# A change to a kernel

A Trainium2 kernel in raw Bass. Each change is traced through the code before it is run; then its result is given, and at the end why.

## The inputs

The reference program's inputs, by name, type and shape:

~~~text
L0_attn_x: float32 [2, 1024, 128]
L0_attn_Wq: float32 [128, 128]
L0_attn_Wk: float32 [128, 128]
L0_attn_Wv: float32 [128, 128]
L0_attn_q_gamma: float32 [8]
L0_attn_q_beta: float32 [8]
L0_attn_k_gamma: float32 [8]
L0_attn_k_beta: float32 [8]
L0_attn_Wo: float32 [128, 128]
L0_attn_bo: float32 [128]
L0_ffn_gate_w: float32 [16, 128]
L0_ffn_gate_b: float32 [16]
L0_ffn_We1: float32 [16, 128, 64]
L0_ffn_be1: float32 [16, 64]
L0_ffn_We2: float32 [16, 64, 128]
L0_ffn_be2: float32 [16, 128]
L0_ffn_We3: float32 [16, 128, 64]
L0_ffn_be3: float32 [16, 64]
L0_ffn_ws1: float32 [128, 128]
L0_ffn_bs1: float32 [128]
L0_ffn_ws2: float32 [128, 128]
L0_ffn_bs2: float32 [128]
L0_ffn_ws3: float32 [128, 128]
L0_ffn_bs3: float32 [128]
~~~

## The kernel

This version passes the check below. Parts that the changes do not touch are left out, as marked.

~~~python
from contextlib import ExitStack
import numpy as np
import concourse.bass as bass
from concourse import mybir
F32 = mybir.dt.float32
BF16 = mybir.dt.bfloat16
I32 = mybir.dt.int32
ALU = mybir.AluOpType
ACT = mybir.ActivationFunctionType
AX = mybir.AxisListType
P = 128
B, S, D = 2, 1024, 128
H, HD = 16, 8
E, INTER, NGRP = 16, 64, 4
CH = 512
NX = B * S // CH
TPC = CH // P
KT = S // P
G = 4
NG = H // G
NA = NX * NG
PAIRS = E // 2
UNITS = PAIRS + 1
BIAS_STEP = 1
SCALE = float(HD) ** -0.5
# ... lines 26 to 31 left out
VC = HD + 1
MASKED = -1e30
RSQRT_SEED = 0x5F3759DF
TWO_ONES = float(np.array([0x3F803F80], np.uint32).view(np.float32)[0])
P_RING, V_RING, T_RING = 6, 4, 9
ACC_BANK, Y_BANK = 7, 6
Y_LAST = "y_leave"
PAIR_BANKS = {"scores": ((0, 1), (2, 3)), "max": ((4, 5), (2, 3), (0, 1))}
SINGLE_BANKS = (6, 5, 4, 3, 2)
# ... lines 41 to 46 stand in the diff
    out.append(([[(m, 4 * c + 1, 0, 384, 128), (m, 4 * c + 3, 384, 128, 384)] for m in range(2)], (slice(0, 4, 3), slice(4, 8, 3))))
    out.append(([[(m, 4 * c + 2, 256 * m, 256, 256) for m in range(2)]], (slice(0, 8, 2),)))
    return out
def max_units_of(c):
    units = [("full", qt, [m], CH) for qt in range(TPC) for m in range(2)] if c else []
    units += [("diag", qt, [0, 1], P * (qt + 1)) for qt in range(2)]
    return units + [("diag", qt, [m], P * (qt + 1)) for qt in range(2, TPC) for m in range(2)]
def split_of(a):
    return "mneg_dve" if a < SPLIT_ON_DVE else "mneg"
def chunk_of(kind, arg):
    if kind in ("qkv", "qkv_read"):
        return arg // TPC
    return arg if kind in NUDGED else None
def unit(n):
    return (n - 1) % UNITS
FILLS_READ = {"weights": ("weights_read", "act"), "weights2": ("weights2_read", "act"), "xT": ("xT_read", "act"),
              "qkv": ("qkv_read", "act"), "wcenter": ("wcenter_read", "act"), "qkv0": ("v_read", "values"), "qT": ("qT_rest", "dve"), "kT": ("kT_rest", "dve"),
              "mturn": ("mcopy", "act"), "oT": ("oT_read", "dve"), "onT": ("onT_read", "act"),
              "proj": ("proj_read", "dve"), "x2T": ("x2T_read", "act"), "gate": ("gate_read", "dve"),
              "cT": ("cT_read", "act"), "moeV": ("moe_v", "act"), "moeU": ("moe_a", "experts"), "yturn": ("final", "dve"), "max": ("maxred", "maxima"), "scores": ("exp", "exps")}
READS = {stage: reader for stage, reader in FILLS_READ.values()}
LENGTHS = {
# ... lines 69 to 75 left out
    "dve": {"stats": 1.7, "norm0": 1.75, "norm": 3.4, "tables": 1.9, "consts": .4, "halved": .1, "products": 1.0,
            "headsum0": .38, "headsum": 1.6, "headrstd": 3.1, "rope_q": 1.7, "rope_k": 1.7, "kT_low_dve": .6,
            "qT_rest": 1.1, "kT_rest": 1.1, "maxred": .6, "oT_read": .55,
            "proj_read": .6, "norm2": 3.5, "gate_read": .45, "route1": 1.8, "route2": 3.25, "route3": 3.45, "mmin": .2,
            "mneg_dve": .4, "moe_a": .68, "moe_h_dve": .62, "final": .65},
    "pool": {"ones": .3, "xbo": 1.25, "join": .75, "rstd_pool": 6.0, "rope_pool": 6.7, "rope_join": 4.3, "mneg": .5,
             "tables_pool": 2.8, "qT_low": 1.12, "kT_low": 1.12, "mask": .55, "moe_g": 1.24, "moe_h": 1.24},
# ... lines 83 to 87 left out
LOCKING = {"tables_pool": .2, "rope_pool": 1.1, "rope_join": 1.1, "rstd_pool": .6, "mneg": .1, "qT_low": 1.1, "kT_low": 1.1, "moe_g": 1.1, "moe_h": 1.1, "xbo": 1.2}
LOCKED = ("moe_h_dve", "rope_q", "rope_k", "norm", "norm2", "headrstd", "route1", "route2", "route3")
READY_AT = {"weights": 4.5, "weights2": 4.5, "stats": 4.3, "xT": 4.6, "tables": 4.8, "qT_low": 6.0, "xbo": 9.0,
            ("norm", 1): 24.0, ("xT", 1): 20.0, ("xT", 2): 44.0, ("norm", 2): 44.0, ("xT", 3): 90.0, ("norm", 3): 90.0, ("xbo", 2): 60.0, ("xbo", 3): 100.0}
NUDGED = ("xT", "xT_read", "norm", "headsum", "rstd_pool", "rope_pool", "rope_join", "qT", "kT", "qT_lead", "kT_lead",
          "qT_rest", "kT_rest", "qT_low", "kT_low", "xbo", "norm2", "norm2_apply", "onT", "proj", "proj_read", "gate", "gate_read",
# ... lines 94 to 96 left out
def bank_options(kind):
    if kind in PAIR_BANKS:
# ... lines 99 to 109 stand in the diff
        assert (kind, arg) not in needs
        needs[kind, arg] = [q for q in after if q is not None]
        urgency[kind, arg] = key
    def stacked_last(x, which):
        return ("stack" if (x, which) != (0, 1) else "stack_act", (x, which, 2))
    def old(kind, arg, ok):
        return (kind, arg) if ok else None
# ... lines 117 to 122 left out
    add("tables", 0, -60)
    add("tables_pool", 0, -15, ("tables", 0))
    add("consts", 0, -20, ("tables", 0))
    add("halved", 0, -2, ("norm", 2))
    add("ones", 0, -40)
    add("ones", 1, -39)
    def window(lo, hi, what):
        return {stage: lo + n * (hi - lo) / len(what) for n, stage in enumerate(what)}
    for x in range(NX):
        lo, hi = PREP_WINDOWS[x]
        tiles = range(TPC * x, TPC * x + TPC)
        names = ["xT", "xT_read", "norm"] if x else ["xT", "xT_read", "stats"]
        names += [n for t in tiles for n in ((("qkv", t), ("qkv_read", t)) if x else (("qkv0", t), ("square", t), ("products", t), ("join", t), ("headsum0", t)))]
        names += (["headsum", *ROPE_OF[x]] if x else ["headrstd", "rope_q", "rope_k"]) + ["qT", "qT_lead", "qT_rest", "kT", "kT_lead", "kT_rest"]
        names += (["qT_low", "kT_low"] if x else ["kT_low_dve", "qT_low", "norm0"] + [("v_read", t) for t in tiles]) + ["xbo"]
        at = window(lo, hi, names)
        p = x - 1
        valued = [("v_read" if t < TPC else "qkv_read", t) for t in tiles]
        add("xT", x, at["xT"], old("qkv" if x > 1 else "qkv0", TPC * x - 1, x))
        add("xT_read", x, at["xT_read"], ("xT", x))
        if x:
            add("norm", x, at["norm"], ("norm" if x > 1 else "norm0", x - 1), old("headsum", x - 2, x >= 3), ("headrstd", 0) if x == 2 else None,
# ... lines 145 to 155 stand in the diff
                add("qkv0", t, at["qkv0", t], ("xT_read", 0), ("wcenter_read", 0), old("qkv0", t - 1, t))
                add("square", t, at["square", t], ("qkv0", t))
                add("products", t, at["products", t], ("square", t), ("tables", 0))
                add("join", t, at["join", t], ("products", t))
                add("headsum0", t, at["headsum0", t], ("square", t))
                add("v_read", t, at["v_read", t], ("square", t), ("products", t), ("norm0", 0), ("ones", 0), old("v_read", t - 1, t))
            add("headrstd", 0, at["headrstd"], ("stats", 0), *[("headsum0", t) for t in tiles])
# ... lines 163 to 169 stand in the diff
            add(k + "T_rest", x, at[k + "T_rest"], (k + "T_lead", x))
            low = "kT_low_dve" if (x, w) == (0, 1) else k + "T_low"
            add(low, x, at[low], (k + "T_rest", x), old("qT_low", x, w and x))
            stack = "stack" if (x, w) != (0, 1) else "stack_act"
            add(stack, (x, w, 0), at[k + "T_lead"], (k + "T_lead", x),
                ("scores", banks[burst_end[first[NG * (x - 1)] - 1]]) if x >= 2 and w == 0 else None,
                old("stack", (x, 0, 2), w and x))
            add(stack, (x, w, 1), at[k + "T_rest"], (k + "T_rest", x), (stack, (x, w, 0)))
            add(stack, (x, w, 2), at[low], (low, x), (stack, (x, w, 1)))
# ... lines 179 to 193 stand in the diff
    for n, (s, i) in enumerate(banks):
# ... lines 195 to 201 stand in the diff
            add("mask", (s, i), s + i / 2, ("exp", (s, i)))
        if n == burst_end[s]:
            add("pv", s, s + PV_LAG, old("pv", s - 1, s), ("exp", (s, i)), old("v_read", TPC - 1, s == 0),
                *[("mask", (s, j)) for j in range(i + 1) if masked],
                old("leave", a - 1, k == 0 and a))
            if s + 1 == first[a + 1]:
                add("leave", a, s + 1, ("pv", s), old("oT", a - 1, a))
                add("oT", a, s + 1, ("leave", a))
                add("oT_read", a, s + 1, ("oT", a), old("onT", a // NG - 1, a >= NG and a % NG == 0), old("oT_read", a - 1, a))
    for x in range(NX):
        lo, hi = EPILOGUE_WINDOWS[x]
        names = ("onT onT_read proj proj_read norm2 norm2_apply x2T x2T_read gate gate_read gate_exp route1 route2 route3 "
                 "cT cT_read cstore").split()
        at = window(lo, hi, names)
        chain = {"onT": [("oT_read", NG * x + NG - 1)], "proj": [("weights2_read", 0)], "proj_read": [("xbo", x)],
                 "norm2": [old("norm2_apply", x - 1, x)], "norm2_apply": [old("x2T", x - 1, x)], "x2T_read": [old("moeU", (x - 2, UNITS - 1), x >= 2)],
                 "cT_read": [old("cstore", x - 1, x), old("moe_y", (x - 1, BIAS_STEP), x), ("halved", 0)],
                 }
        for n, name in enumerate(names):
            add(name, x, at[name], old(names[n - 1], x, n), *chain.get(name, []))
        add("cload", x, at["cstore"], ("cstore", x), old(WEIGHT_OF[x - 1], (x - 1, UNITS - 1), x))
        lo, hi = MOE_WINDOWS[x]
        for n in range(UNITS):
            key = lo + n * (hi - lo) / UNITS
            g = UNITS * x + n
            def back(kind, d):
                return old(kind, divmod(g - d, UNITS), g >= d)
            weighted = WEIGHT_OF[x] if n else "moe_g"
            add("moeV", (x, n), key, ("x2T_read", x), back("moeU", 1))
            add("moe_v", (x, n), key, ("halved", 0), ("moeV", (x, n)), back("moe_g", V_RING), back("moe_t", 1))
            add("moeU", (x, n), key, ("moeV", (x, n)))
            add("moe_t", (x, n), key, ("moeU", (x, n)), ("moe_v", (x, n)), back("moe_y", T_RING))
            add("moe_a", (x, n), key, ("moe_t", (x, n)), back("moe_a", 1))
            add("moe_g", (x, n), key, ("moe_a", (x, n)), back("moe_g", 1))
            if n:
                add(WEIGHT_OF[x], (x, n), key, ("moe_g", (x, n)), ("cload", x), old(WEIGHT_OF[x], (x, n - 1), n > 1))
            add("moe_y", (x, n), key, (weighted, (x, n)), back("moe_y", 1),
                old("y_leave", x - 1, n == 0 and x), old("cT_read", x, n == BIAS_STEP))
        add("y_leave", x, hi, ("moe_y", (x, UNITS - 1)), old("yturn", x - 1, x))
        add("yturn", x, hi, ("y_leave", x))
        add("final", x, hi, ("yturn", x))
        add("store", x, hi, ("final", x))
    for kind, arg in urgency:
# ... lines 245 to 255 stand in the diff
            return (1.35, .9, .45)[arg[2]]
# ... lines 257 to 263 stand in the diff
    for stage, after in needs.items():
        missing[stage] = len(after)
# ... lines 266 to 274 left out
    unread, pending = {}, {reader: [] for _, reader in FILLS_READ.values()}
    def is_free(bank, now):
        return bank not in unread and bank_free[bank] <= now
    def banks_for(kind, arg, now):
        if kind in FILLS_READ:
            return next((banks for banks in bank_options(kind) if all(is_free(q, now) for q in banks)), None)
# ... lines 281 to 286 left out
        for engine in LENGTHS:
# ... lines 288 to 347 left out
PREP_WINDOWS = ((-282.3, -241.5), (-192.9, -118.6), (269.8, 447.0), (500.9, 602.6))
EPILOGUE_WINDOWS = ((-268.0, -266.3), (-631.0, -532.6), (262.1, 401.0), (76.9, 130.6))
MOE_WINDOWS = ((52.4, 357.9), (166.5, 310.2), (303.6, 553.6), (401.9, 560.1))
# ... lines 351 to 433 left out
SPLIT_ON_DVE = NG
ROPE_OF = ((),) + (("rstd_pool", "rope_pool", "rope_join"),) * 3
MAX_WINDOWS = ((-426.8, -188.6), (-155.7, -69.0), (189.1, 416.2), (251.0, 464.3), (-462.2, -423.6), (7.8, 14.5), (28.4, 110.8),
 (-69.1, 119.7), (-103.7, 198.3), (-78.2, 218.9), (146.6, 167.7), (9.9, 134.8), (-395.5, 3.6), (42.8, 217.5),
 (164.4, 286.8), (175.8, 226.6))
# ... lines 439 to 445 stand in the diff
FILL = {key: n for n, key in enumerate(FILLS)}
FILL_BANK = list(FILL_BANKS.values())
LAST_SCORES = {a: ("scores", max(q for q in BANK_LIST if BURSTS[q[0]][0] == a)) for a in range(NA)}
POS = {stage: n for n, stage in enumerate(SCHEDULE)}
# ... lines 450 to 457 stand in the diff
            return ctx.enter_context(nc.sbuf_tensor(name, shape, dt))
        def sem(name):
            return ctx.enter_context(nc.semaphore(name))
        psum = ctx.enter_context(nc.psum_tensor("psum", [P, 8, 512], F32))
# ... lines 462 to 471 stand in the diff
        rowb = sb("rowb", [P, 4 * HD + P + E])
        gb = rowb[:, 0:4 * HD].rearrange("p (n d) -> p n d", d=HD)
        bo_b = rowb[:, 4 * HD:4 * HD + P]
        gate_bb = rowb[:, 4 * HD + P:]
        gb_rot = sb("gb_rot", [P, 4, HD])
        g_cos = sb("g_cos", [P, 2, TPC, 2, 2, HD])
        g_sin = sb("g_sin", [P, 2, TPC, 2, 2, HD])
        g_add = sb("g_add", [P, 2, TPC, 2, 2, HD])
# ... lines 480 to 485 left out
        b2 = sb("b2", [E + 1, P])
        xs = sb("xs", [P, NX, TPC, P])
        xnT = sb("xnT", [P, CH])
        stats = sb("stats", [P, TPC, 6])
# ... lines 490 to 496 left out
        qk = sb("qk", [P, TPC, 2, 2, HD, H // 2])
        sq = sb("sq", [P, TPC, 2, 2, H // 2, HD])
# ... lines 499 to 505 left out
        v_ones = sb("v_ones", [P, B, KT, H, VC])
        mx_full = sb("mx_full", [P, 2, TPC, 2, 2])
        mx_diag = sb("mx_diag", [P, 2, TPC, 2, 2])
# ... lines 509 to 530 left out
        ld_x = [sem(f"ld_x{i}") for i in range(NX)]
# ... lines 532 to 539 left out
        stacked = [sem(f"stacked{i}") for i in range(NX)]
        maxrow_in = [sem(f"maxrow_in{i}") for i in range(2)]
        stored = sem("stored")
        work_full = sem("work_full")
# ... lines 544 to 555 left out
        masked = sem("masked")
        pool_chain = sem("pool_chain")
# ... lines 558 to 563 left out
        consts = sem("consts")
        tables_ready = sem("tables_ready")
        sums_ready = sem("sums_ready")
        min_ready = sem("min_ready")
        chain = sem("chain")
        max_free = sem("max_free")
# ... lines 570 to 589 left out
        def rows(par):
            return slice(ROWS * par, ROWS * (par + 1))
        def turned(kind, arg):
            return FILL[kind, arg] + 1
        def tables_of(engine, c, chained):
            def affine(m, w, i):
                return m[:, 2 * w + i, :].unsqueeze(1).unsqueeze(1).broadcast_to([P, TPC, 2, HD])
            cos, sin = [rope[:, TPC * c:TPC * c + TPC, i, :].unsqueeze(2).broadcast_to([P, TPC, 2, HD]) for i in range(2)]
            for w in range(2):
                engine.tensor_tensor(g_cos[:, c, :, w, :, :], cos, affine(gb, w, 0), ALU.mult)
                engine.tensor_tensor(g_sin[:, c, :, w, :, :], sin, affine(gb_rot, w, 0), ALU.mult)
                engine.tensor_tensor(g_add[:, c, :, w, :, :], cos, affine(gb, w, 1), ALU.mult)
                last = engine.tensor_tensor(g_tmp[:, c, :, w, :, :], sin, affine(gb_rot, w, 1), ALU.mult)
            chained(last)
            return engine.tensor_tensor(g_add[:, c, :, :, :, :], g_add[:, c, :, :, :, :], g_tmp[:, c, :, :, :, :], ALU.add)
        def flat(m):
            return m[:, :, :, :, :, :].rearrange("p t w r a b -> p (t w r a) b")
        def heads(m):
            return m[:, :, :, :, :, :].rearrange("p t w r d m -> p (t w r) d m")
        def table(g, c):
            return g[:, c, :, :, :, :].rearrange("p t w r d -> p (t w r d)").unsqueeze(2).broadcast_to(
                [P, TPC * 4 * HD, H // 2])
        def rope_products(engine, x, chained):
# ... lines 613 to 627 stand in the diff
            if n == 1:
                engine.wait_ge(ld_combine, 32 * (x + 1))
            engine.wait_ge(gate_done, UNITS * x + n + 1)
# ... lines 631 to 637 stand in the diff
                if which == 0 and x >= 2:
                    engine.wait_ge(work_full, turned(*LAST_SCORES[NG * (x - 1) - 1]))
# ... lines 640 to 650 left out
            for t in [t for t, p in enumerate(terms) if p == part]:
                engine.dma_start(dst[t::HD], parts[:, which, part, :]).then_inc(done, 16)
        def split_maxima(engine, a, chained):
            m = mx_diag[:, a % 2, :, :, :]
            if a >= 1:
                engine.wait_ge(work_full, turned("mturn", a - 1))
            hi, lo = [negmax[:, :, :, r, :] for r in range(2)]
            chained(engine.tensor_copy(hi, m))
            engine.tensor_tensor(lo, m, hi, ALU.subtract).then_inc(neg_ready, 1)
# ... lines 660 to 663 left out
        def _(sp):
            sp.dma_start(mats[:, :, :], c_mats).then_inc(ld_attn, 16)
            sp.dma_start(rowb[:, :], vectors.partition_broadcast(P)).then_inc(ld_tabs, 16)
            sp.dma_start(tabs[:, :], c_tabs).then_inc(ld_tabs, 16)
            sp.dma_start(xs[:, 1, :, :], x_v[1]).then_inc(ld_x[1], 16)
# ... lines 669 to 671 left out
            for i in range(2, NX):
                sp.dma_start(xs[:, i, :, :], x_v[i]).then_inc(ld_x[i], 16)
            for kind, arg in SCHEDULE:
                if kind == "stack":
# ... lines 676 to 682 stand in the diff
                                     maxT[4 * par:4 * par + 4, arg % 2, :]).then_inc(maxrow_in[arg % 2], 16)
                elif kind == "cstore":
                    x = arg
                    sp.wait_ge(work_read_act, frees("act", turned("cT", x)))
                    sp.dma_start(combine_dram[x], combT[0:E, :]).then_inc(st_combine, 16)
# ... lines 688 to 696 left out
                elif kind == "store":
                    sp.wait_ge(work_read_dve, frees("dve", turned("yturn", arg)))
                    sp.dma_start(out_v[arg], xs[:, arg, :, :]).then_inc(stored, 16)
            sp.wait_ge(stored, 16 * NX)
        @block.tensor
        def _(pe):
            reads = {"act": work_read_act, "dve": work_read_dve, "experts": u_read, "maxima": max_free, "exps": exp_done,
# ... lines 704 to 716 left out
            def weights():
# ... lines 718 to 721 left out
                pe.transpose(w[:, 2 * P:3 * P], w_raw[:, 2, :], ident).then_inc(work_full, 1)
# ... lines 723 to 726 left out
            def weights2():
                w = fill("weights2", 0)
                pe.wait_ge(ld_gate, 16)
                pe.transpose(w[:, 0:P], w_raw[:, 3, :], ident)
                pe.transpose(w[:, P:P + E], gate_raw, mats[0:E, 0, 0:E]).then_inc(work_full, 1)
            def turn(kind, arg, src, tiles=TPC):
                w = fill(kind, arg)
                for t in range(tiles):
                    last = pe.transpose(w[:, t * P:(t + 1) * P], src(t), ident)
                last.then_inc(work_full, 1)
            def qkv(tile):
                x, t = tile // TPC, tile % TPC
                w = fill("qkv" if x else "qkv0", tile)
                if tile == 0:
                    pe.wait_ge(work_read_act, frees("act", turned("wcenter", 0)))
                pe.wait_ge(work_read_act, frees("act", turned("xT", x)))
                pe.matmul(w[:, 0:3 * P], xnT[:, t * P:(t + 1) * P], w_qkv[:, :], start=True, stop=True
# ... lines 744 to 750 stand in the diff
                w = wpair("max", (a, u))
                nm = len(pairs)
# ... lines 753 to 767 stand in the diff
                pe.wait_ge(neg_ready, a + 1)
                wb = w.bitcast(BF16)
                for qt in range(TPC):
                    src = negmax[:, qt, :, :, :].rearrange("p a r m -> p (a r m)")
                    last = pe.transpose(wb[0:8, qt * P:(qt + 1) * P], src, ident_bf[:, :])
                last.then_inc(work_full, 1)
# ... lines 774 to 780 stand in the diff
                    pe.wait_ge(maxrow_in[a % 2], 32 * (a // 2 + 1))
                for m, kt, col, cols, q0 in bursts_of(c)[k][0][i]:
                    for par in range(2):
                        last = pe.matmul(w[:, par, col:col + cols], k_st[rows(par), b, 2 * g + m, kt * P:(kt + 1) * P],
                                         q_st[rows(par), x % 2, 2 * g + m, q0:q0 + cols],
                                         start=True, stop=True)
                last.then_inc(work_full, 1)
# ... lines 788 to 794 stand in the diff
                    pe.wait_ge(values_read, TPC)
                if MASKS_TO[s]:
                    pe.wait_ge(masked, MASKS_TO[s])
                if k == 0 and a >= 1:
                    pe.wait_ge(o_ready, a)
                todo = [(kt, 2 * m + par, BANKS[s, i], col, cols, q0) for i, pieces in enumerate(bursts_of(c)[k][0])
                        for m, kt, col, cols, q0 in pieces for par in range(2)]
                for kt, j, n, col, cols, q0 in sorted(todo):
                    last = pe.matmul(acc[32 * j:32 * j + VC, q0:q0 + cols], v_ones[:, b, kt, G * g + j, :],
                                     probs[:, n % P_RING, j % 2, col:col + cols], start=(kt == 0),
                                     stop=(k == len(bursts_of(c)) - 1), tile_position=(0, 32 * j),
                                     skip_group_check=True)
# ... lines 807 to 835 left out
            def moe_sum(x, n):
# ... lines 837 to 843 left out
                last = pe.matmul(y, w2[:, unit(n), :], mh[:, at % T_RING, :], start=(n == 0), stop=(n == UNITS - 1),
                                 skip_group_check=True)
# ... lines 846 to 849 left out
            for kind, arg in SCHEDULE:
# ... lines 851 to 881 left out
                elif kind == "onT":
                    pe.wait_ge(work_read_dve, frees("dve", turned("oT", NG * arg + NG - 1)))
# ... lines 884 to 901 left out
        def _(act):
            act.dma_start(xs[:, 0, :, :], x_v[0]).then_inc(ld_x[0], 16)
            act.dma_start(w_raw[:, :, :], w_attn).then_inc(ld_attn, 16)
            def exp(s, i):
                n = BANKS[s, i]
                act.wait_ge(work_full, turned("scores", (s, i)))
                if n >= P_RING:
                    old = next(q for q in range(len(BURSTS)) if BANKS_TO[q] > n - P_RING)
                    act.wait_ge(pv_done, old + 1)
                act.activation(probs[:, n % P_RING, :, :], wpair("scores", (s, i)), ACT.Exp,
                               scale=SCALE).then_inc(exp_done, 1)
            def keep(kind, arg, dst, cols):
                act.wait_ge(work_full, turned(kind, arg))
# ... lines 915 to 921 stand in the diff
                    act.wait_ge(roped_ready, x - 1)
                else:
                    act.wait_ge(first_sums, TPC)
                both = w[:, 0:2 * P].rearrange("p (n d m) -> p n d m", n=4, d=HD)
                act.copy(qk[:, t, :, :, :, :].rearrange("p w r d m -> p (w r) d m"), both)
                act.activation(sq[:, t, :, :, :, :].rearrange("p w r m d -> p (w r) d m"), both, ACT.Square)
                if t == 0:
                    act.wait_ge(v_set, b + 1)
# ... lines 930 to 936 stand in the diff
                if t == 0:
                    act.wait_ge(v_set, 1)
# ... lines 939 to 942 left out
            def first_squares(t):
                act.wait_ge(work_full, turned("qkv0", t))
                both = wbank("qkv0", t)[:, 0:2 * P].rearrange("p (n d m) -> p n d m", n=4, d=HD)
                act.activation(sq[:, t, :, :, :, :].rearrange("p w r m d -> p (w r) d m"), both, ACT.Square
                               ).then_inc(squared, 1)
            def leading_part(kind, x):
                which = int(kind == "kT")
# ... lines 950 to 953 left out
            def moe_linear(x, n):
                at = UNITS * x + n
                act.wait_ge(work_full, turned("moeV", (x, n)))
                if at == 0:
                    act.wait_ge(consts, 2)
# ... lines 959 to 982 left out
            def leave(a):
                act.wait_ge(pv_done, max(s for s, (q, _) in enumerate(BURSTS) if q == a) + 1)
# ... lines 985 to 987 left out
            for kind, arg in SCHEDULE:
# ... lines 989 to 1016 left out
                elif kind == "cT_read":
                    act.wait_ge(work_full, turned("cT", arg))
                    if arg == 0:
                        act.wait_ge(consts, 2)
# ... lines 1021 to 1023 left out
                    act.copy(combT[0:E, :], wbank("cT", arg)[0:E, :]).then_inc(work_read_act, 1)
# ... lines 1025 to 1027 left out
                elif kind == "mcopy":
                    act.wait_ge(work_full, turned("mturn", arg))
                    if arg >= 2:
                        act.wait_ge(maxrow_in[arg % 2], 32 * (arg // 2))
                    act.copy(maxT[:, arg % 2, :], wbank("mturn", arg).bitcast(BF16)[0:8, 0:CH]).then_inc(work_read_act, 1)
# ... lines 1033 to 1042 left out
        def _(pool):
# ... lines 1044 to 1048 left out
            def head_rstd(x):
# ... lines 1050 to 1062 left out
                link(pool.tensor_scalar(h, h, SCALED ** -2, None, ALU.mult))
                link(pool.tensor_scalar(t, h, -10.0 / 3.0, None, ALU.add))
                link(pool.tensor_tensor(t, t, h, ALU.mult))
# ... lines 1066 to 1074 stand in the diff
            def lower_parts(kind, x):
                which = int(kind == "kT")
# ... lines 1077 to 1082 left out
            for kind, arg in SCHEDULE:
                if kind == "ones":
                    if arg:
                        blank_keys(arg)
                    pool.memset(v_ones[:, arg, :, :, HD:VC], 1.0).then_inc(v_set, 1)
# ... lines 1088 to 1091 left out
                elif kind == "xbo":
                    if arg == 0:
                        pool.wait_ge(ld_tabs, 16 * N_TABS)
                    pool.wait_ge(work_full, turned("xT", arg))
                    pool.wait_ge(norm_ready, arg + 1)
                    pool.tensor_tensor(xs[:, arg, :, :], xs[:, arg, :, :],
                                       bo_b.unsqueeze(1).broadcast_to([P, TPC, P]), ALU.add
                                       ).then_inc(xbo_ready, 1)
                elif kind == "tables_pool":
                    pool.wait_ge(tables_ready, 1)
                    link(tables_of(pool, 1, link))
                elif kind == "rstd_pool":
# ... lines 1104 to 1109 stand in the diff
                elif kind == "mneg":
                    max_split(arg)
                elif kind in ("qT_low", "kT_low"):
                    lower_parts(kind[:2], arg)
# ... lines 1114 to 1120 stand in the diff
                        v = w[:, q, :]
                        last = pool.affine_select(out=v, in_=v, compare_op=ALU.is_ge, fill=0.0, base=0,
                                                  pattern=[[0, v.shape[1]], [1, P]], channel_multiplier=-1)
                    last.then_inc(masked, 1)
# ... lines 1125 to 1133 left out
        def _(dve):
# ... lines 1135 to 1175 left out
            def head_sums(x):
                dve.wait_ge(work_read_act, frees("act", turned("qkv", TPC * x + TPC - 1)))
# ... lines 1178 to 1180 left out
            def first_products(t):
# ... lines 1182 to 1187 left out
                dst = roped[:, t, :, :, :, :].rearrange("p w r d m -> p (w r) d m")
                sin = g_sin[:, 0, t, :, :, :].rearrange("p w r d -> p (w r) d")
# ... lines 1190 to 1194 left out
            def first_head_sums(t):
                dve.wait_ge(squared, t + 1)
                n = 2 * H
                dve.tensor_reduce(ssum[:, n * t:n * t + n], sq[:, t, :, :, :, :].rearrange("p w r m d -> p (w r m) d"),
                                  AX.X, ALU.add).then_inc(first_sums, 1)
# ... lines 1200 to 1203 left out
            def first_rope(w):
                dve.wait_ge(joined, TPC)
                r = hrstd[:, :].rearrange("p (t n m) -> p t n m", t=TPC, m=H // 2)
                for par in range(2):
                    s = roped[:, :, w, par, :, :]
                    last = dve.tensor_tensor(s, s, r[:, :, 2 * w + par, :].unsqueeze(2).broadcast_to(
                        [P, TPC, HD, H // 2]), ALU.mult)
                link(last)
                for par in range(2):
                    s = roped[:, :, w, par, :, :]
                    last = dve.tensor_tensor(s, s, g_add[:, 0, :, w, par, :].unsqueeze(3).broadcast_to(
                        [P, TPC, HD, H // 2]), ALU.add)
                last.then_inc(first_roped, 1)
            def remainder(kind, x):
                which = int(kind == "kT")
# ... lines 1219 to 1226 left out
                dve.tensor_copy(parts[:, which, 1, :], resid[:, which, :]).then_inc(part_mid, 1)
            def first_lower_part():
# ... lines 1229 to 1250 stand in the diff
                if g == 0 and a:
                    dve.wait_ge(work_full, turned("onT", a // NG - 1))
                w = wbank("oT", a).rearrange("p (t j v) -> p t j v", t=TPC, j=G)
                r = rden[:, a % 2, :, :, :]
                link(dve.reciprocal(r, w[:, :, :, HD:HD + 1]))
                dst = o_norm[:, :, G * HD * g:G * HD * (g + 1)].rearrange("p t (j d) -> p t j d", j=G)
                last = dve.tensor_tensor(dst, w[:, :, :, 0:HD], r.broadcast_to([P, TPC, G, HD]), ALU.mult)
                last.then_inc(work_read_dve, 1)
            def two_largest(v, ranks, width, t, small, out_mask):
                link(dve.tensor_reduce(small[0], v, AX.X, ALU.max))
                for turn in range(2):
                    link(dve.tensor_tensor(t[0], v if turn == 0 else t[2], wide(small[0], width), ALU.is_equal))
                    link(dve.tensor_tensor(t[0], t[0], ranks, ALU.mult))
                    link(dve.tensor_reduce(small[1], t[0], AX.X, ALU.max))
                    link(dve.tensor_tensor(t[1 + 2 * turn], t[0], wide(small[1], width), ALU.is_equal))
                    if turn == 0:
                        link(dve.scalar_tensor_tensor(out=t[2], in0=t[1], scalar=3 * MASKED, in1=v,
                                                      op0=ALU.mult, op1=ALU.add))
                        link(dve.tensor_reduce(small[0], t[2], AX.X, ALU.max))
# ... lines 1270 to 1291 left out
            def route2(x):
# ... lines 1293 to 1296 left out
                link(dve.tensor_tensor(grouped(lg[:, 4, :, :]), grouped(lg[:, 3, :, :]), wide(per[0], E // NGRP), ALU.mult))
                link(dve.tensor_tensor(grouped(lg[:, 5, :, :]), grouped(lg[:, 4, :, :]), wide(per[1], E // NGRP), ALU.add))
            def route3(x):
                two_largest(lg[:, 5, :, :], rank.unsqueeze(1).broadcast_to([P, TPC, E]), E,
# ... lines 1301 to 1308 left out
            def tables():
# ... lines 1310 to 1312 left out
                tables_of(dve, 0, link).then_inc(tables_ready, 1)
# ... lines 1314 to 1316 left out
            for kind, arg in SCHEDULE:
                if kind == "tables":
# ... lines 1319 to 1325 stand in the diff
                    dve.tensor_scalar(b3h[:, :], b3, 0.5, None, ALU.mult)
                    dve.tensor_scalar(b1h[:, :], b1, 0.5, None, ALU.mult).then_inc(consts, 1)
                elif kind == "stats":
# ... lines 1329 to 1332 left out
                elif kind == "norm":
# ... lines 1334 to 1336 left out
                    elif arg == 3:
                        dve.wait_ge(work_read_act, frees("act", turned("qkv", TPC * arg - TPC - 1)))
# ... lines 1339 to 1355 left out
                elif kind == "mneg_dve":
                    dve.wait_ge(max_free, MAXES[arg, len(max_units_of(0)) - 1] + 1)
# ... lines 1358 to 1377 left out
                elif kind == "mmin":
                    m = mx_diag[:, arg % 2, :, :, :]
                    dve.wait_ge(max_free, MAXES[arg, len(max_units_of(1)) - 1] + 1)
                    dve.tensor_tensor(m, m, mx_full[:, arg % 2, :, :, :], ALU.min).then_inc(min_ready, 1)
# ... lines 1382 to 1390 left out
def shape_constants():
    f = np.float32
    ident = np.eye(P, dtype=f)
    center = (ident - np.kron(np.eye(H, dtype=f), np.full((HD, HD), 1.0 / HD, f))).astype(f)
    by_parity = np.arange(P).reshape(H // 2, 2, HD).transpose(1, 2, 0).reshape(-1)
# ... lines 1396 to 1402 stand in the diff
    sin[:, 0:HD // 2] *= -1
    rope = np.stack([cos, sin], axis=1).reshape(KT, P, 2 * HD).transpose(1, 0, 2).reshape(P, -1)
    rank = np.broadcast_to(np.arange(E, 0, -1, dtype=f), (P, E))
    return {"c_mats": np.stack([ident, center, whole_mean], axis=1), "c_tabs": np.concatenate([causal, rope, rank], axis=1)}
def laid_out(attn, ffn):
    def by_pair(w):
        return w.reshape(PAIRS, P, -1).transpose(1, 0, 2).reshape(P, -1)
    up = [np.concatenate([ffn["We" + n].transpose(1, 0, 2).reshape(D, -1), ffn["ws" + n]], axis=1) for n in "13"]
    down = np.concatenate([by_pair(ffn["We2"]), ffn["ws2"]], axis=1)
    bias = [np.concatenate([by_pair(ffn["be" + n]), ffn["bs" + n][:, None]], axis=1) for n in "13"]
    return {"x": attn["x"], "w_attn": np.stack([attn["W" + n] for n in "qkvo"], axis=1), "gate_w": ffn["gate_w"],
            "vectors": np.concatenate([attn[n] for n in ("q_gamma", "q_beta", "k_gamma", "k_beta", "bo")] + [ffn["gate_b"]]),
            "w_moe": np.concatenate(up + [down] + bias, axis=1),
            "b_moe": np.concatenate([ffn["be2"], ffn["bs2"][None]], axis=0)}
def kernel(**inputs):
# ... lines 1418 to 1420 left out
    attn, ffn = [{n[len(head):]: np.asarray(a) for n, a in inputs.items() if n.startswith(head)} for head in ("L0_attn_", "L0_ffn_")]
# ... lines 1422 to 1431 left out
~~~

## The check

Each version is built for the chip and then run in the instruction-level simulator with its race detector on. The run must end, and the outputs must be finite and agree with the reference within bounds. A version can fail by a data race, a semaphore race, a deadlock, NaN or inf, wrong values, a read of memory that it has not written, or a refusal by the build. The simulator fills memory that was never written with NaN and refuses most reads of bytes that still belong to an earlier tile.

## Change 1, to the kernel above

~~~diff
--- before.py
+++ after.py
@@ -41,6 +41,12 @@
 SCALED = .375
 NEWTON = SCALED * (1 + 8.8e-4)
 MOE_COLS = 3 * UNITS * P
+def seq_of(x):
+    return x % B
+def half_of(x):
+    return x // B
+def keys_of(x):
+    return [y for y in range(x + 1) if seq_of(y) == seq_of(x)]
 def bursts_of(c):
     out = [([[(m, kt, 0, CH, 0)] for m in range(2)], None) for kt in range(4 * c)]
     out.append(([[(m, 4 * c, 0, CH, 0)] for m in range(2)], (slice(0, 8, 4),)))
@@ -99,11 +105,11 @@
         return PAIR_BANKS[kind]
     return tuple((q,) for q in SINGLE_BANKS if q != Y_BANK or kind not in ("moeU", "moeV", "cT", "yturn"))
 def plan():
-    bursts = [(a, k) for a in range(NA) for k in range(len(bursts_of(a // NG % 2)))]
+    bursts = [(a, k) for a in range(NA) for k in range(len(bursts_of(half_of(a // NG))))]
     first = {a: min(s for s, (q, _) in enumerate(bursts) if q == a) for a in range(NA)}
     first[NA] = len(bursts)
-    banks = [(s, i) for s, (a, k) in enumerate(bursts) for i in range(len(bursts_of(a // NG % 2)[k][0]))]
-    units = [(a, u) for a in range(NA) for u in range(len(max_units_of(a // NG % 2)))]
+    banks = [(s, i) for s, (a, k) in enumerate(bursts) for i in range(len(bursts_of(half_of(a // NG))[k][0]))]
+    units = [(a, u) for a in range(NA) for u in range(len(max_units_of(half_of(a // NG))))]
     burst_end = {s: max(n for n, (q, _) in enumerate(banks) if q == s) for s in range(len(bursts))}
     needs, urgency = {}, {}
     def add(kind, arg, key, *after):
@@ -145,11 +151,11 @@
                 ("qkv_read" if x == 3 else "v_read", TPC * (x - 1) - 1) if x >= 2 else None)
             for t in tiles:
                 add("qkv", t, at["qkv", t], ("xT_read", x), old("qkv" if t > TPC else "qkv0", t - 1, t))
-                add("qkv_read", t, at["qkv_read", t], ("qkv", t), ("norm", x), ("ones", x // 2),
+                add("qkv_read", t, at["qkv_read", t], ("qkv", t), ("norm", x), ("ones", seq_of(x)),
                     (ROPE_OF[p][-1], p) if x >= 2 else ("headsum0", TPC - 1))
             add("headsum", x, at["headsum"], *[("qkv_read", t) for t in tiles], ("headrstd", 0) if x == 1 else None)
             for n, name in enumerate(ROPE_OF[x]):
-                add(name, x, at[name], ((("headsum",) + ROPE_OF[x])[n], x), ("tables_pool", 0), ("kT", p))
+                add(name, x, at[name], ((("headsum",) + ROPE_OF[x])[n], x), ("tables_pool" if half_of(x) else "tables", 0), ("kT", p))
         else:
             add("stats", 0, at["stats"])
             for t in tiles:
@@ -163,7 +169,7 @@
             add("rope_q", 0, at["rope_q"], ("headrstd", 0), *[("join", t) for t in tiles])
             add("rope_k", 0, at["rope_k"], ("rope_q", 0))
             add("norm0", 0, at["norm0"], ("stats", 0))
-        add("xbo", x, at["xbo"], ("xT", x), ("norm" if x else "stats", x))
+        add("xbo", x, at["xbo"], ("xT", x), ("norm" if x else "stats", x), ("tables_pool", 0))
         for w, k in enumerate("qk"):
             add(k + "T", x, at[k + "T"], (ROPE_OF[x][-1], x) if x else ("rope_" + k, 0), old("qT", x, w))
             add(k + "T_lead", x, at[k + "T_lead"], (k + "T", x), stacked_last(p, 1) if x else None, old("qT_lead", x, w))
@@ -179,15 +185,15 @@
     for n, (a, u) in enumerate(units):
         x = a // NG
         lo, hi = MAX_WINDOWS[a]
-        count = len(max_units_of(x % 2))
+        count = len(max_units_of(half_of(x)))
         key = lo + u * (hi - lo) / count
-        add("max", (a, u), key, ("consts", 0), *[stacked_last(y, w) for y in range(x - x % 2, x + 1) for w in range(2)],
+        add("max", (a, u), key, ("consts", 0), *[stacked_last(y, w) for y in keys_of(x) for w in range(2)],
             old("max", units[n - 1], n), old("mturn", a - 2, u == 0 and a >= 2))
         add("maxred", (a, u), key, ("max", (a, u)), old("maxred", units[n - 1], n), (split_of(a - 2), a - 2) if u == 0 and a >= 2 else None)
         if u == count - 1:
-            if x % 2:
+            if half_of(x):
                 add("mmin", a, hi, ("maxred", (a, u)))
-            add(split_of(a), a, hi, ("mmin", a) if x % 2 else ("maxred", (a, u)), old("mturn", a - 1, a))
+            add(split_of(a), a, hi, ("mmin", a) if half_of(x) else ("maxred", (a, u)), old("mturn", a - 1, a))
             add("mturn", a, hi, (split_of(a), a))
             add("mcopy", a, hi, ("mturn", a), old("mrow", a - 2, a >= 2))
             add("mrow", a, hi, ("mcopy", a))
@@ -195,7 +201,7 @@
         a, k = bursts[s]
         prev = banks[n - 1] if n else None
         reuse = next((q for q in range(len(bursts)) if burst_end[q] >= n - P_RING), None) if n >= P_RING else None
-        masked = bursts_of(a // NG % 2)[k][1] is not None
+        masked = bursts_of(half_of(a // NG))[k][1] is not None
         add("scores", (s, i), s + i / 2, old("scores", prev, n), old("mrow", a, k == 0 and i == 0))
         add("exp", (s, i), s + i / 2, ("scores", (s, i)), old("exp", prev, n), old("pv", reuse, reuse is not None))
         if masked:
@@ -245,11 +251,11 @@
         urgency[kind, arg] += NUDGES.get((kind, chunk_of(kind, arg)), 0.0)
     def length(kind, arg):
         if kind in ("max", "maxred"):
-            what, _, heads, keys = max_units_of(arg[0] // NG % 2)[arg[1]]
+            what, _, heads, keys = max_units_of(half_of(arg[0] // NG))[arg[1]]
             cols = len(heads) * keys
             if kind == "max":
-                return cols / 2100 + .1
-            return 2 * cols / 960 + .07 + (what == "diag") * .1 * 2 * len(heads)
+                return (cols + 2 * P * len(heads) * (what == "diag")) / 2100 + .12
+            return 2 * cols / 960 + .07
         if kind == "moe_y" and arg[1] == BIAS_STEP:
             return 1.9
         if kind in ("stack", "stack_act"):
@@ -257,7 +263,7 @@
         if kind == "ones" and arg == 1:
             return 4.0
         if kind == "pv":
-            return 1.0 if bursts[arg][1] < len(bursts_of(bursts[arg][0] // NG % 2)) - 1 else .55
+            return 1.0 if bursts[arg][1] < len(bursts_of(half_of(bursts[arg][0] // NG))) - 1 else .55
         return LENGTHS[ENGINE[kind]][kind]
     users = {stage: [] for stage in needs}
     missing, ready_at = {}, {}
@@ -439,7 +445,7 @@
 BURSTS, BANK_LIST, UNIT_LIST, SCHEDULE, FILL_BANKS = plan()
 BANKS = {key: n for n, key in enumerate(BANK_LIST)}
 BANKS_TO = {s: max(n for (q, _), n in BANKS.items() if q == s) + 1 for s in range(len(BURSTS))}
-MASKED_BANKS = [q for q in BANK_LIST if bursts_of(BURSTS[q[0]][0] // NG % 2)[BURSTS[q[0]][1]][1] is not None]
+MASKED_BANKS = [q for q in BANK_LIST if bursts_of(half_of(BURSTS[q[0]][0] // NG))[BURSTS[q[0]][1]][1] is not None]
 MASKS_TO = {s: sum(q <= s for q, _ in MASKED_BANKS) for s in range(len(BURSTS))}
 MAXES = {key: n for n, key in enumerate(UNIT_LIST)}
 FILLS = list(FILL_BANKS)
@@ -450,8 +456,7 @@
 def frees(reader, upto):
     return sum(FILLS_READ[kind][1] == reader for kind, _ in FILLS[:upto])
 def layer_kernel(nc, x, w_attn, gate_w, vectors, w_moe, b_moe, c_mats, c_tabs, out):
-    x_v = x.rearrange("b (h t p) d -> (b h) p t d", p=P, t=TPC)
-    out_v = out.rearrange("b (h t p) d -> (b h) p t d", p=P, t=TPC)
+    x_v, out_v = [[m.rearrange("b (h t p) d -> b h p t d", p=P, t=TPC)[seq_of(i), half_of(i)] for i in range(NX)] for m in (x, out)]
     combine_dram = nc.dram_tensor("combine_scratch", [NX, E, CH], F32, kind="Internal").ap()
     with ExitStack() as ctx:
         def sb(name, shape, dt=F32):
@@ -462,10 +467,11 @@
         mats = sb("mats", [P, 3, P])
         ident, center, whole_mean = [mats[:, i, :] for i in range(3)]
         ident_bf = sb("ident_bf", [P, P], BF16)
-        tabs = sb("tabs", [P, CH + KT * 2 * HD + E])
-        causal = tabs[:, 0:CH]
-        rope = tabs[:, CH:CH + KT * 2 * HD].rearrange("p (k i d) -> p k i d", i=2, d=HD)
-        rank = tabs[:, CH + KT * 2 * HD:]
+        tabs = sb("tabs", [P, P + KT * 2 * HD + E])
+        causal = tabs[:, 0:P]
+        rope = tabs[:, P:P + KT * 2 * HD].rearrange("p (k i d) -> p k i d", i=2, d=HD)
+        rank = tabs[:, P + KT * 2 * HD:]
+        causal_bf = sb("causal_bf", [P, P], BF16)
         w_raw = sb("w_raw", [P, 4, P])
         w_qkv = sb("w_qkv", [P, 3 * P])
         w_o = sb("w_o", [P, P + E])
@@ -613,15 +619,15 @@
             chained(engine.tensor_tensor(
                 heads(qk), heads(qk), hrstd[:, :].rearrange("p (n m) -> p n m", m=H // 2).unsqueeze(2).broadcast_to(
                     [P, TPC * 4, HD, H // 2]), ALU.mult))
-            engine.tensor_tensor(flat(sq), flat(qk), table(g_cos, x % 2), ALU.mult)
-            sin = g_sin[:, x % 2, :, :, :, :].rearrange("p t w r d -> p (t w r) d")
+            engine.tensor_tensor(flat(sq), flat(qk), table(g_cos, half_of(x)), ALU.mult)
+            sin = g_sin[:, half_of(x), :, :, :, :].rearrange("p t w r d -> p (t w r) d")
             for j in range(2):
                 last = engine.tensor_tensor(heads(roped)[:, :, 4 * j:4 * j + 4, :], heads(qk)[:, :, 1 - j::2, :],
                                             sin[:, :, 4 * j:4 * j + 4].unsqueeze(3).broadcast_to([P, TPC * 4, 4, H // 2]),
                                             ALU.mult)
             chained(last)
         def rope_joined(engine, x, chained):
-            chained(engine.tensor_tensor(flat(sq), flat(sq), table(g_add, x % 2), ALU.add))
+            chained(engine.tensor_tensor(flat(sq), flat(sq), table(g_add, half_of(x)), ALU.add))
             return engine.tensor_tensor(flat(roped), flat(roped), flat(sq), ALU.add)
         def weight(engine, x, n):
             u = unit(n)
@@ -631,7 +637,7 @@
             h = mh[:, (UNITS * x + n) % T_RING, :]
             engine.tensor_tensor(h, h, comb_b[:, u, :], ALU.mult).then_inc(weighted, 1)
         def stack(engine, x, which, part, done):
-            b, c = x // 2, x % 2
+            b, c = seq_of(x), half_of(x)
             terms = (TERMS_Q, TERMS_K)[which]
             dst = k_st[:, b, :, c * CH:(c + 1) * CH] if which else q_st[:, x % 2, :, :]
             if part == 0:
@@ -676,7 +682,7 @@
                     stack(sp, *arg, stacked[arg[0]])
                 elif kind == "mrow":
                     x, g = arg // NG, arg % NG
-                    b, c = x // 2, x % 2
+                    b, c = seq_of(x), half_of(x)
                     sp.wait_ge(work_read_act, frees("act", turned("mturn", arg)))
                     for par in range(2):
                         sp.dma_start(q_st[ROWS * par + KM:ROWS * (par + 1), x % 2, 2 * g:2 * g + 2, :],
@@ -744,7 +750,7 @@
                           ).then_inc(work_full, 1)
             def maxima(a, u):
                 x, g = a // NG, a % NG
-                b, c = x // 2, x % 2
+                b, c = seq_of(x), half_of(x)
                 n = MAXES[a, u]
                 what, qt, pairs, keys = max_units_of(c)[u]
                 fill("max", (a, u))
@@ -753,15 +759,20 @@
                 if n == 0:
                     pe.wait_ge(consts, 1)
                 if u == 0:
-                    for y in range(2 * b, x + 1):
+                    for y in keys_of(x):
                         wait_stacked(pe, y)
+                if what == "diag":
+                    for par in range(2):
+                        v = w[:, par, 0:nm * keys].rearrange("p (m k) -> p m k", m=nm)[:, :, keys - P:keys]
+                        pe.matmul(v, ident_bf[:, :], causal_bf[:, :].unsqueeze(1).broadcast_to([P, nm, P]),
+                                  start=True, stop=False, skip_group_check=True)
                 k0, q0 = c * CH if what == "diag" else 0, qt * P
                 for i, m in enumerate(pairs):
                     for par in range(2):
                         r = slice(ROWS * par, ROWS * par + KM)
                         last = pe.matmul(w[:, par, i * keys:(i + 1) * keys], q_st[r, x % 2, 2 * g + m, q0:q0 + P],
                                          k_st[r, b, 2 * g + m, k0:k0 + keys],
-                                         start=True, stop=True, skip_group_check=True)
+                                         start=(what == "full"), stop=True, skip_group_check=True)
                 last.then_inc(work_full, 1)
             def max_turn(a):
                 w = fill("mturn", a)
@@ -774,7 +785,7 @@
             def scores(s, i):
                 a, k = BURSTS[s]
                 x, g = a // NG, a % NG
-                b, c = x // 2, x % 2
+                b, c = seq_of(x), half_of(x)
                 fill("scores", (s, i))
                 w = wpair("scores", (s, i))
                 if k == 0 and i == 0:
@@ -788,7 +799,7 @@
             def pv(s):
                 a, k = BURSTS[s]
                 x, g = a // NG, a % NG
-                b, c = x // 2, x % 2
+                b, c = seq_of(x), half_of(x)
                 acc = bank(ACC_BANK)
                 pe.wait_ge(exp_done, BANKS_TO[s])
                 if s == 0:
@@ -915,7 +926,7 @@
                 act.copy(dst, wbank(kind, arg)[:, 0:cols]).then_inc(work_read_act, 1)
             def qkv(tile):
                 x, t = tile // TPC, tile % TPC
-                b = x // 2
+                b = seq_of(x)
                 act.wait_ge(work_full, turned("qkv", tile))
                 w = wbank("qkv", tile)
                 if x >= 2:
@@ -930,7 +941,7 @@
                     act.wait_ge(norm_ready, x + 1)
                 values(x, t, w).then_inc(work_read_act, 1)
             def values(x, t, w):
-                return act.activation(v_ones[:, x // 2, TPC * (x % 2) + t, :, 0:HD],
+                return act.activation(v_ones[:, seq_of(x), TPC * half_of(x) + t, :, 0:HD],
                                       w[:, 2 * P:3 * P].rearrange("p (h d) -> p h d", h=H), ACT.Copy,
                                       scale=rstd[:, x % 2, t:t + 1])
             def first_values(t):
@@ -1066,9 +1077,9 @@
                 link(pool.tensor_scalar(t, t, 5.0, None, ALU.add))
                 link(pool.tensor_tensor(hrstd[:, :], t, z, ALU.mult))
             def max_split(a):
-                c = a // NG % 2
+                c = half_of(a // NG)
                 if c:
-                    pool.wait_ge(min_ready, NG * (a // NG // 2) + a % NG + 1)
+                    pool.wait_ge(min_ready, sum(half_of(q // NG) for q in range(a + 1)))
                 else:
                     pool.wait_ge(max_free, MAXES[a, len(max_units_of(c)) - 1] + 1)
                 split_maxima(pool, a, link)
@@ -1104,6 +1115,7 @@
                     head_rstd(arg)
                 elif kind == "rope_pool":
                     pool.wait_ge(work_full, turned("kT", arg - 1))
+                    pool.wait_ge(tables_ready, 1)
                     rope_products(pool, arg, link)
                 elif kind == "rope_join":
                     rope_joined(pool, arg, link).then_inc(roped_ready, 1)
@@ -1114,7 +1126,7 @@
                 elif kind == "mask":
                     s, i = arg
                     a, k = BURSTS[s]
-                    blocks, n = bursts_of(a // NG % 2)[k][1], BANKS[arg]
+                    blocks, n = bursts_of(half_of(a // NG))[k][1], BANKS[arg]
                     pool.wait_ge(exp_done, n + 1)
                     w = probs[:, n % P_RING, :, :].rearrange("p a (r q) -> p (a r) q", q=P)
                     for q in blocks:
@@ -1229,22 +1241,14 @@
                 dve.wait_ge(part_mid, 2)
                 dve.tensor_tensor(parts[:, 1, 2, :], resid[:, 1, :], parts[:, 1, 1, :], ALU.subtract).then_inc(first_low, 1)
             def maxima(a, u):
-                what, qt, pairs, keys = max_units_of(a // NG % 2)[u]
+                what, qt, pairs, keys = max_units_of(half_of(a // NG))[u]
                 nm = len(pairs)
                 w = wpair("max", (a, u))[:, :, 0:nm * keys].rearrange("p a (m k) -> p a m k", m=nm)
                 dst = mx_full if what == "full" else mx_diag
                 if u == 0 and a >= 2:
                     dve.wait_ge(neg_ready, a - 1)
                 dve.wait_ge(work_full, turned("max", (a, u)))
-                if what == "full":
-                    last = dve.tensor_reduce(dst[:, a % 2, qt, :, pairs[0]:pairs[0] + nm], w, AX.X, ALU.max, negate=True)
-                else:
-                    for par in range(2):
-                        for i, m in enumerate(pairs):
-                            last = dve.tensor_tensor_reduce(
-                                w[:, par, i, :], w[:, par, i, :], causal[:, CH - keys:], -1.0, -MASKED, ALU.add,
-                                ALU.min, dst[:, a % 2, qt, par, m:m + 1])
-                last.then_inc(max_free, 1)
+                dve.tensor_reduce(dst[:, a % 2, qt, :, pairs[0]:pairs[0] + nm], w, AX.X, ALU.max, negate=True).then_inc(max_free, 1)
             def normalise(a):
                 g = a % NG
                 dve.wait_ge(work_full, turned("oT", a))
@@ -1319,7 +1323,8 @@
                     tables()
                 elif kind == "consts":
                     dve.wait_ge(ld_attn, 16 * N_ATTN)
-                    dve.tensor_copy(ident_bf[:, :], ident).then_inc(consts, 1)
+                    dve.tensor_copy(ident_bf[:, :], ident)
+                    dve.tensor_copy(causal_bf[:, :], causal).then_inc(consts, 1)
                 elif kind == "halved":
                     dve.wait_ge(ld_moe, 16 * N_MOE)
                     dve.memset(ones_col[:, :], 1.0)
@@ -1396,7 +1401,7 @@
     center = center[:, by_parity]
     whole_mean = ident - f(1.0 / P)
     q, k = np.arange(P)[:, None], np.arange(P)[None, :]
-    causal = np.concatenate([np.zeros((P, CH - P), f), np.where(k > q, f(MASKED), f(0)).astype(f)], axis=1)
+    causal = np.where(k > q, f(MASKED), f(0)).astype(f)
     di = np.arange(0, HD, 2, dtype=f) / f(HD)
     theta = np.arange(S, dtype=f)[:, None] * np.exp(-di * f(np.log(10000.0)))
     cos, sin = (np.repeat(fn(theta.astype(f)), 2, axis=1).astype(f) for fn in (np.cos, np.sin))
~~~

### Trace

**Step 1. Inventory, in diff order.**
- `seq_of`, `half_of`, `keys_of`: chunk x becomes (sequence x%2, half x//2) instead of (x//2, x%2).
- `plan()`: burst and unit tables, `("ones", seq_of(x))`, rope dependencies, `xbo` after `tables_pool`, `max` dependencies, `mmin` conditions, `length`.
- `MASKED_BANKS`: same remap. `x_v`, `out_v`: lists of DRAM views.
- `tabs`: causal shrinks from 512 to 128 columns; new `causal_bf` [128,128] bf16.
- `rope_products`, `rope_joined`: table index `half_of(x)`. `stack`, `mrow`, PE `scores`, `pv`: `b, c` remapped.
- PE `maxima`: `keys_of`, and a mask matmul per parity into the max bank pair; data matmuls `start=(what == "full")`.
- ACT `qkv`, `values`: `v_ones` index and `v_set` count.
- Pool `max_split`: `min_ready` count. `rope_pool`: new wait on `tables_ready`. `mask`: remap.
- DVE `maxima`: one `tensor_reduce` for both kinds. `consts`: second copy. Host: causal [128,128].

**Step 2. Chunk map.** x=0..3 gives (b,c) = (0,0), (1,0), (0,1), (1,1). `keys_of` gives [0], [1], [0,2], [1,3]. `x_v[i]` indexes a `b h p t d` view with two integers, leaving [128, 4, 128], which matches `xs[:, i, :, :]`. Input and output use the same list, so rows return to their places.

**Step 3. Are `k_st` and `v_ones` for sequence 1 prepared in time?** Sequence 1 is now first used at x=1, not x=2. `ones` arg 1 runs `blank_keys(1)` and then the memset with `.then_inc(v_set, 1)`. The body of `blank_keys` is left out; if it touches `k_st[:, 1]`, the stack DMAs of x=1 must come later. ACT `qkv` at tile 4 has b=1 and runs `act.wait_ge(v_set, b + 1)`, so 2. Head sums wait on ACT's `qkv` reads, and rope, `kT`, the parts and the stack follow from them. That closes the order, and the plan has `("ones", 1)` before tile 4's read. At x=2, b=0 and the wait is 1, already met. At x=3 it is 2.

**Step 4. Overwrites in `k_st`, `q_st`.** x=2 writes `k_st[:, 0, :, 512:1024]` while chunk 0 scores may read columns 0:512: disjoint. x=3 does the same for b=1. `q_st[:, x % 2]` is unchanged; x=2 waits `turned(*LAST_SCORES[3])`, the end of chunk 0, and x=3 waits for a=7. Both remain right because that slot never depended on the sequence.

**Step 5. Rope tables.** x=1 now reads `g_cos[:, 0]`, written by DVE. Could Pool reach it before DVE finishes? `pool.wait_ge(tables_ready, 1)` was added in `rope_pool`, and DVE increments it on the last addition. `rope_join` follows on Pool. x=2 and x=3 read half 1, written by Pool; the plan needs `("tables_pool", 0)` there, and the code wraps that result in `link`. The cores each keep to their own partitions, so no cross-core read arises. `g_tmp` is indexed by c as well.

**Step 6. `xbo` with the new dependency.** `tables_pool` needs only `tables`, which needs no `xbo`, so no cycle forms. It adds a place in the order, no semaphore.

**Step 7. `consts`.** `causal_bf` is copied from `tabs`, but the stage waits only `ld_attn`. Is `tabs` loaded? The plan puts `("tables", 0)` first on the same queue; `tables_of` reads `rope`, another slice of `tabs`, filled by the same DMA. The explicit wait in `tables()` sits in left-out lines, but `rope` comes from this very transfer, so a completed wait covers `causal`. The increment sits on the second copy; VectorE is strict FIFO, and `ident_bf` is the earlier write. PE waits `consts` 1 at n == 0, before either bf16 operand is used by `maxima` or `max_turn`.

**Step 8. Mask matmul operands.** out[q,k] = sum over p of ident[p,q]·causal[p,k] = causal[q,k], with MASKED where k > q. Both operands are bf16 in SBUF with K=128. The moving operand is [128, nm, 128], at most 256 columns, with a step-0 middle dimension. The output is the last 128 keys of each head: qt=0, keys 128, columns 0:128 and 128:256; qt=1, keys 256, columns 128:256 and 384:512; qt=3, nm=1, columns 384:512. Each stays in one 2 KiB bank, since nm·keys is at most 512.

**Step 9. Written bits.** Does a data matmul with `start=False` add to old bank contents outside the mask's columns? The Trainium skill's PSUM page states that `first_mm` clears the bits over the whole bank in the quadrants written, all four here. Only mask columns are set afterwards. For qt=1, head 0 writes 0:256: 0:128 has clear bits and overwrites, 128:256 adds. Head 1 likewise on 256:512. No second `start` intervenes in that bank; parity 1 uses the other bank. Full units keep `start=True`.

**Step 10. Row tiles.** Parities use different row ranges but separate banks, as before. The mask uses all 128 rows, then a parity tile writes the same bank. The PSUM page's measured collision is between different row tiles of one tiling mode; a full-array matmul shares its rows with the tile that follows, and matmuls complete in program order. This access is not that case.

**Step 11. Values and reduction.** An unmasked entry is score + 0; a masked one is about -1e30, finite. At least k=q is unmasked, so the row maximum is right. `w` is [128, 2, nm, keys], reduced over X into `mx_diag[:, a % 2, qt, :, ...]` of [128, 2, nm], negated, the sign convention of `mx_full`, so `mmin` with `ALU.min` is consistent. `max_free` still gains one per unit, on the single instruction, after the `work_full` wait. One PSUM input is legal for VectorE.

**Step 12. Counts.** `mmin` now runs for a=8..15. `min_ready` wait: a=8 gives 1, a=11 gives 4, a=15 gives 8. The `maxred` chain keeps ascending a. a=4..7 have half 0 and wait `max_free` at unit 5 of six, correct. `mneg_dve` covers a<4, half 0, and uses `max_units_of(0)`. Its successor `mmin` uses `max_units_of(1)`, correct for a of 8 and up.

**Step 13. PV and masks.** Chunk 1 reads `v_ones[:, 1]` tiles 0..3, filled by ACT at x=1 before its rope, stack and scores. Chunk 2 reads b=0 tiles 0..7: the first four by `values_read`, the rest by the x=2 chain. `MASKED_BANKS`, `bursts_of` and Pool `mask` all use `half_of`, so the `masked` counts agree.

**Step 14. Leftovers.** SBUF shrinks by 1536 bytes and grows by 256 per partition. `c_tabs` width equals `tabs`: 128 + 128 + 16. A use of the old 512-wide `causal` in unprinted lines cannot be excluded; the printed one is gone. The new planner order can only deadlock if an engine wait lacks a plan dependency; the new wait `tables_ready` has one at x=1, and later chunks have it through `tables_pool`.

**Step 15. Weighing.** No printed line shows a fault. The riskiest new access is the `start=False` accumulation onto the mask's columns, closed by the whole-bank clear of the `start=True` mask matmul. Next is `k_st`/`v_ones` of sequence 1 at x=1, closed by `act.wait_ge(v_set, b + 1)`. The version is expected to pass.

Verdict before the run: it passes the check (chance of passing: 83 in 100).

### Result

The version failed with a data race.

~~~text
RaceCondition: Single-core race (core 0)
READ(mx_diag) without proper synchronization with prior op WRITE(mx_diag) which is DVE instruction #404, but this READ is only synchronized with DVE instructions through #403.
Prior Instruction I-5410 : DVE TensorTensor wait:S[max_free]>=90 out=[dt.float32@mx_diag_set:[[32, 128], [1, 16]]] in=[dt.float32@mx_diag_set:[[32, 128], [1, 16]], dt.float32@mx_full_set:[[32, 128], [1, 16]]] op=AluOpType.min  update:S[min_ready]++1
Current Instruction I-4456 :  PL TensorCopy wait:S[work_full]>=185 out=[dt.bfloat16@negmax_set:[[32, 128], [4, 8], [1, 2]]] in=[dt.float32@mx_diag_set:[[32, 128], [1, 16]]]  update:S[pool_chain]++1
~~~

## Trying a fix

The message pairs DVE's `mmin` write of `mx_diag` (#404) with Pool's `split_maxima` copy. With 6 units for each of a=0..7 and 14 from a=8, `max_free`>=90 is 48+3*14, so #404 is `mmin` of a=10. Pool's `min_ready` wait for a=10 is 3, yet it covers only #403. Likely #403 is `mmin` of a=11: `MAX_WINDOWS` ends are 167.7 for a=10 and 134.8 for a=11, and the plan has no edge between their `mmin` stages, so 11 can precede 10. The changed line with `sum(half_of(q // NG) ...)` counts by a; the remap gave these a an `mmin`. A repair can count increments in DVE's queue order. Counting in `SCHEDULE` leaves the plan alone, unlike a new edge. No other printed place counts `mmin`.

~~~diff
--- before.py
+++ after.py
@@ -1080,5 +1080,5 @@
                 c = half_of(a // NG)
                 if c:
-                    pool.wait_ge(min_ready, sum(half_of(q // NG) for q in range(a + 1)))
+                    pool.wait_ge(min_ready, sum(kind == "mmin" for kind, _ in SCHEDULE[:POS["mmin", a] + 1]))
                 else:
                     pool.wait_ge(max_free, MAXES[a, len(max_units_of(c)) - 1] + 1)
~~~

DVE walks `SCHEDULE` in order, so the new count includes the `mmin` of the same a: in the inferred order, 4 for a=10 and 3 for a=11. Each split follows its own `mmin` in the plan, so the larger wait closes no cycle. An uncounted increment comes after the counted ones on the same engine. The schedule, instruction count and space stay as they are. The remaining risk is a second fault in the remap that this race hid. Chance of passing: 80 in 100.

The patched version passed the check.

The passing run confirms that Pool's waits on `min_ready`, counted in `SCHEDULE`, cure the race; the patched version was not run on a chip. That #403 is `mmin` 11 stays an inference from the plan. With the `mmin` stages in group order the patch would have changed no count, so its pass shows that `SCHEDULE` holds them in another order. DVE issues in that order anyway, so no order beyond need is added and no part of the change is given up. `MASKS_TO` also counts by index over stages with no edge between them, the `mask` stages. There the printed keys rise from bank to bank and the `exp` stages are chained, so no printed line inverts them.

## Why change 1 failed

A counting wait covers an instruction when that many increments cannot arrive without its own. This rule comes from the code and the message. Before the change groups 10 and 11 had half 0, used no `mmin`, and Pool waited on `max_free`, whose units are chained. A chip has the same race, since the engines meet through semaphores. How far results would move is not run: `hi` and `lo` may come from different values.

The trace in hindsight. Step 12 went wrong. It recited "a=8 gives 1, a=11 gives 4, a=15 gives 8" and leaned on "The `maxred` chain keeps ascending a". That chain orders `maxred`, not `mmin`. It was assumed that increments of `min_ready` arrive in group order.

The printed line `add("mmin", a, hi, ("maxred", (a, u)))` and the windows of groups 10 and 11 were visible before the run, so Step 15's "No printed line shows a fault" was false too. Inverted keys permit a swap but do not force one: groups 14 and 15 end at 286.8 and 226.6, used `mmin` before the change as well, and that kernel passed.

Step 12 also calls `mmin` the "successor" of `mneg_dve`; they serve different groups, below 4 and from 8 up.

Step 14 looked only for deadlock in the planner's new order. A missing dependency can also let a counting wait be met by the wrong increment, and that question was not asked.

To carry over. When a remap changes which groups increment a counting semaphore, check that no wait's number can be reached without the increment it needs. Dependencies can ensure that, and so can the queue order of the one engine that makes the increments, if the count is taken from its schedule. Increments may change places where each wait still counts its own. Compare the urgency keys of neighbouring groups that have become producers.
